# Hand-synchronised Flamingo block: shared-expert down-projection drain moved earlier, ranking matmuls reordered, and filler matmuls added to keep the tensor engine clocked up

A Trainium2 kernel in raw Bass, reviewed for correctness before it was run.

## The reference

~~~python
import numpy as np
import jax
import jax.numpy as jnp
def _softmax(x, axis=-1):
    return jax.nn.softmax(x, axis=axis)
def _gelu(x):
    return jax.nn.gelu(x, approximate=True)
def _silu(x):
    return jax.nn.silu(x)
def _sigmoid(x):
    return jax.nn.sigmoid(x)
def _layernorm(x, axis=-1, eps=1e-05):
    m = jnp.mean(x, axis=axis, keepdims=True)
    v = jnp.var(x, axis=axis, keepdims=True)
    return (x - m) / jnp.sqrt(v + eps)
def _scatter_add(tgt, idx, src, axis=0):
    return tgt.at[idx].add(src)
def _segment_sum(src, seg, n):
    return jax.ops.segment_sum(src, seg, n)
kernel_name = 'mk_flamingo_gated_d1_seqx_r8_34ac9a'
def setup_inputs(seed: int=0):
    np.random.seed(seed)
    _w = jnp.asarray
    def _rec_inputs():
        import jax
        import jax.numpy as jnp
        _rk = jax.random.key(seed)
        x = 0.0003765 + 1 * jax.random.normal(jax.random.fold_in(_rk, 1), (16, 128, 256), jnp.float32)
        _lenS = 128 - jax.random.randint(jax.random.fold_in(_rk, 7), (16,), 0, max(1, 128 // 4) + 1, jnp.int32)
        _lenS2 = 128 - jax.random.randint(jax.random.fold_in(_rk, 8), (16,), 0, max(1, 128 // 4) + 1, jnp.int32)
        _ctx_2048P = jax.random.normal(jax.random.fold_in(_rk, 11), (16, 16, 256), jnp.float32)
        _ctx_2048c = jax.random.dirichlet(jax.random.fold_in(_rk, 511), 0.3 * jnp.ones((16,), jnp.float32), (16, 128))
        _ctx_2048t = jnp.einsum('bsk,bkd->bsd', _ctx_2048c, _ctx_2048P)
        _ctx_2048t = _ctx_2048t * jax.lax.rsqrt(jnp.mean(jnp.square(_ctx_2048t)) + 1e-12) * 0.953939
        ctx_2048 = -0.000292821 + 1.00034 * (_ctx_2048t + 0.3 * jax.random.normal(jax.random.fold_in(_rk, 611), (16, 128, 256), jnp.float32))
        _g = jax.random.normal(jax.random.fold_in(_rk, 9001), (2, 1), jnp.float32)
        _g = jnp.sign(_g) * jnp.maximum(jnp.abs(_g), 1.0) + (_g == 0) * 1.0
        g_xattn = _g[0]
        g_ffn = _g[1]
        return (x, ctx_2048, g_xattn, g_ffn)
    x, ctx_2048, g_xattn, g_ffn = _rec_inputs()
    def _L0_xattn_setup():
        import jax, jax.numpy as jnp
        import numpy as np
        key = jax.random.key(seed)
        k1, k2, k3, k4, k5 = jax.random.split(key, 5)
        B, D_MODEL, L = (2, 128, 256)
        HEAD_DIM = 8
        H = D_MODEL // HEAD_DIM
        return {'k': jax.random.normal(k1, (B, D_MODEL, L), dtype=jnp.float32), 'v': jax.random.normal(k2, (B, D_MODEL, L), dtype=jnp.float32), 'q': jax.random.normal(k3, (B, D_MODEL, L), dtype=jnp.float32), 'ssm_kernel': jax.random.normal(k4, (H, L), dtype=jnp.float32), 'D': jax.random.normal(k5, (H,), dtype=jnp.float32), 'head_dim': HEAD_DIM}
    _L0_xattn_all = _L0_xattn_setup()
    _L0_xattn_in = {k: v for k, v in _L0_xattn_all.items() if k in ('ssm_kernel', 'D')}
    del _L0_xattn_all
    def _L0_ffn_setup():
        import jax, jax.numpy as jnp
        import numpy as np
        B, S, H = (2, 256, 256)
        E, K, F = (32, 4, 176)
        FS = 704
        EPS = 1e-06
        CAP = 128
        key = jax.random.key(seed)
        ks = jax.random.split(key, 10)
        s = 0.02
        return {'hidden_states': jax.random.normal(ks[0], (B, S, H), jnp.float32), 'w_norm': 1.0 + 0.02 * jax.random.normal(ks[1], (H,), jnp.float32), 'w_router': s * jax.random.normal(ks[2], (H, E), jnp.float32), 'w_gate': s * jax.random.normal(ks[3], (E, H, F), jnp.float32), 'w_up': s * jax.random.normal(ks[4], (E, H, F), jnp.float32), 'w_down': s * jax.random.normal(ks[5], (E, F, H), jnp.float32), 'sw_gate': s * jax.random.normal(ks[6], (H, FS), jnp.float32), 'sw_up': s * jax.random.normal(ks[7], (H, FS), jnp.float32), 'sw_down': s * jax.random.normal(ks[8], (FS, H), jnp.float32), 'w_shared_gate': s * jax.random.normal(ks[9], (H, 1), jnp.float32)}
    _L0_ffn_all = _L0_ffn_setup()
    _L0_ffn_in = {k: v for k, v in _L0_ffn_all.items() if k in ('w_norm', 'w_router', 'w_gate', 'w_up', 'w_down', 'sw_gate', 'sw_up', 'sw_down', 'w_shared_gate')}
    del _L0_ffn_all
    return {'x': x, 'ctx_2048': ctx_2048, 'g_xattn': g_xattn, 'g_ffn': g_ffn, 'L0_xattn_ssm_kernel': _L0_xattn_in['ssm_kernel'], 'L0_xattn_D': _L0_xattn_in['D'], 'L0_ffn_w_norm': _L0_ffn_in['w_norm'], 'L0_ffn_w_router': _L0_ffn_in['w_router'], 'L0_ffn_w_gate': _L0_ffn_in['w_gate'], 'L0_ffn_w_up': _L0_ffn_in['w_up'], 'L0_ffn_w_down': _L0_ffn_in['w_down'], 'L0_ffn_sw_gate': _L0_ffn_in['sw_gate'], 'L0_ffn_sw_up': _L0_ffn_in['sw_up'], 'L0_ffn_sw_down': _L0_ffn_in['sw_down'], 'L0_ffn_w_shared_gate': _L0_ffn_in['w_shared_gate']}
def reference(x, ctx_2048, g_xattn, g_ffn, L0_xattn_ssm_kernel, L0_xattn_D, L0_ffn_w_norm, L0_ffn_w_router, L0_ffn_w_gate, L0_ffn_w_up, L0_ffn_w_down, L0_ffn_sw_gate, L0_ffn_sw_up, L0_ffn_sw_down, L0_ffn_w_shared_gate):
    import jax
    import jax.numpy as jnp
    def _L0_xattn_ref(k, v, q, ssm_kernel, D, head_dim):
        import jax, jax.numpy as jnp
        import numpy as np
        B, HD, L = k.shape
        H = HD // head_dim
        fft_size = 2 * L
        k_ = k.reshape(B, H, head_dim, L)
        v_ = v.reshape(B, H, head_dim, L)
        q_ = q.reshape(B, H, head_dim, L)
        kv = jnp.einsum('bhil,bhjl->bijhl', k_, v_)
        kv_f = jnp.fft.rfft(kv, n=fft_size)
        kernel_f = jnp.fft.rfft(ssm_kernel, n=fft_size)
        y = jnp.fft.irfft(kv_f * kernel_f, n=fft_size)[..., :L]
        out = y + kv * D[None, None, None, :, None]
        out = jnp.einsum('bijhl,bhil->bjhl', out, q_)
        out = jnp.transpose(out, (0, 2, 1, 3)).reshape(B, H * head_dim, L)
        return out.astype(k.dtype)
    def _L0_ffn_ref(hidden_states, w_norm, w_router, w_gate, w_up, w_down, sw_gate, sw_up, sw_down, w_shared_gate):
        import jax, jax.numpy as jnp
        import numpy as np
        B, S, H = (2, 256, 256)
        E, K, F = (32, 4, 176)
        FS = 704
        EPS = 1e-06
        CAP = 128
        inp = hidden_states
        xf = inp.astype(jnp.float32)
        var = jnp.mean(xf * xf, axis=-1, keepdims=True)
        x = (w_norm * (xf * jax.lax.rsqrt(var + EPS))).astype(inp.dtype)
        Bq, Sq, Hq = x.shape
        x = x.reshape(-1, Hq)
        T = Bq * Sq
        logits = x @ w_router
        probs = jax.nn.softmax(logits.astype(jnp.float32), axis=-1)
        w_topk, sel = jax.lax.top_k(probs, K)
        w_topk = w_topk.astype(x.dtype)
        flat_e = sel.reshape(-1)
        order = jnp.argsort(flat_e)
        sorted_e = flat_e[order]
        counts = jnp.zeros((E,), jnp.int32).at[flat_e].add(1)
        starts = jnp.cumsum(counts) - counts
        pos = jnp.arange(T * K) - starts[sorted_e]
        tok = order // K
        valid = pos < CAP
        dest = jnp.where(valid, pos, CAP)
        buf = jnp.zeros((E, CAP + 1, Hq), x.dtype).at[sorted_e, dest].set(x[tok])
        buf = buf[:, :CAP]
        g = jnp.einsum('ech,ehf->ecf', buf, w_gate)
        u = jnp.einsum('ech,ehf->ecf', buf, w_up)
        y = jnp.einsum('ecf,efh->ech', jax.nn.silu(g) * u, w_down)
        wv = w_topk.reshape(-1)[order] * valid.astype(x.dtype)
        gath = y[sorted_e, jnp.minimum(pos, CAP - 1)]
        out = jnp.zeros((T, Hq), x.dtype).at[tok].add(gath * wv[:, None])
        sh = jax.nn.silu(x @ sw_gate) * (x @ sw_up) @ sw_down
        sh = jax.nn.sigmoid(x @ w_shared_gate) * sh
        out = out + sh
        return inp + out.reshape(Bq, Sq, Hq)
    x = x + jnp.tanh(g_xattn[0]) * _L0_xattn_ref(ctx_2048, ctx_2048, _layernorm(x, axis=-1), L0_xattn_ssm_kernel, L0_xattn_D, 8)
    x = x + jnp.tanh(g_ffn[0]) * _L0_ffn_ref(_layernorm(x, axis=-1), L0_ffn_w_norm, L0_ffn_w_router, L0_ffn_w_gate, L0_ffn_w_up, L0_ffn_w_down, L0_ffn_sw_gate, L0_ffn_sw_up, L0_ffn_sw_down, L0_ffn_w_shared_gate)
    return x
_drawn_inputs = setup_inputs
def setup_inputs(seed=0):
    import zlib
    import numpy as np
    out = dict(_drawn_inputs(seed))
    spreads = {}
    factors = {'L0_ffn_w_norm': 8.0,
     'L0_ffn_w_router': 8.0,
     'L0_ffn_w_gate': 8.0,
     'L0_ffn_w_up': 8.0,
     'L0_ffn_w_down': 8.0,
     'L0_ffn_sw_gate': 8.0,
     'L0_ffn_sw_up': 8.0,
     'L0_ffn_sw_down': 8.0,
     'L0_ffn_w_shared_gate': 8.0}
    for name, (base, spread) in spreads.items():
        noise = np.random.default_rng([zlib.crc32(name.encode()), seed]).standard_normal(out[name].shape)
        drawn = base * np.exp(spread * noise) if base else spread * noise
        out[name] = jnp.asarray(drawn.astype(out[name].dtype))
    for name, factor in factors.items():
        out[name] = (out[name] * factor).astype(out[name].dtype)
    return out
~~~

## The kernel before

This version passed the check below.

Parts that the change does not touch are left out, as marked.

~~~python
from contextlib import ExitStack
import concourse.bass as bass
from concourse import mybir
F32 = mybir.dt.float32
F32R = mybir.dt.float32r
BF16 = mybir.dt.bfloat16
U32 = mybir.dt.uint32
ALU = mybir.AluOpType
ACT = mybir.ActivationFunctionType
AX = mybir.AxisListType
P = 128
B, S, L = 16, 128, 256
HD = 8
H = S // HD
G, GB = 4, 4
NP_ = H // 2
E, K, F = 32, 4, 176
FC = F // 2
CAP = 128
FS = 704
NF = FS // P
FR = FS - NF * P
NJ = NF + 1
ROW = L + E + 1
NW = E + 2
NR = E + 1
U = 8
ACCR = B * S + CAP
KPAD = 384
KVR = 8
HPARTS = 4
TILES_AT = [[4, 5], [6], [7, 8], [9], [10, 11], [12], [13, 14], [15]]
FAR = 1.0e6
LN_EPS, RMS_EPS = 1e-5, 1e-6
def flamingo_block(nc, x, ctx_in, g_xattn, g_ffn, ssm_kernel, ssm_D, w_norm, w_router, w_gate, w_up,
                   w_down, sw_gate, sw_up, sw_down, w_shared_gate, out):
    scratch_k = nc.dram_tensor("kernel_padded", [H, KPAD], F32).ap()
    buf = nc.dram_tensor("dispatched", [E * CAP, ROW], F32).ap()
    accs = [nc.dram_tensor(f"expert_sum{i}", [ACCR, L], F32).ap() for i in range(2)]
    with ExitStack() as stack:
        def sb(name, shape, dt=F32):
            return stack.enter_context(nc.sbuf_tensor(name, shape, dt))
        def ps(name, shape):
            return stack.enter_context(nc.psum_tensor(name, shape, F32))
        def sem(name):
            return stack.enter_context(nc.semaphore(name))
        x_sb = sb("x_sb", [P, B, L])
        KT, QT, TTN, KVN = 4096, 4096, H * L, KVR * 2 * GB * 2 * 48
        WGU, WD = 2 * 2 * F, 2 * L
        WR = 4
        e_split = [U * WGU, WR * WGU, 2 * 2 * CAP, 2 * 2 * CAP]
        e_rest = [U * WD, U * ROW, 2 * F, 2 * F, 2 * 2 * CAP, U * L]
        ARENA = max(KT + QT + TTN + KVN, sum(e_split) + sum(e_rest))
        with nc.sbuf_tensor("arena", [P, ARENA], F32) as arena:
# ... lines 55 to 61 left out
        TT = arena[:, KT + QT:KT + QT + TTN].rearrange("m (h l) -> m h l", h=H)
# ... lines 63 to 78 left out
        Z = sb("Z", [P, 2, 16, HD, HD])
        oT = sb("oT", [P, 2 * GB, S])
        LO, HI = 0, 1
        def split(name, shape, more=0):
            with nc.sbuf_tensor(name + "_raw", [P, shape[0] * shape[1] + more], F32) as raw:
# ... lines 84 to 102 left out
        lg = sb("lg", [P, GB, NR])
        ident = sb("ident", [P, P])
        flip = sb("flip", [P, P])
        tri = sb("tri", [P, P], BF16)
# ... lines 107 to 134 left out
        M = sb("M", [P, GB, E], BF16)
# ... lines 136 to 144 left out
        Y = ps("Y", [P, 4, 512])
        pg = ps("pg", [P, 512])
        pu = ps("pu", [P, 512])
        pd = ps("pd", [P, 2, L])
        pm = ps("pm", [P, 512])
        down_bank = [pd[:], pg[:].rearrange("p (b l) -> p b l", b=2)]
        tbank = [pg[:], pu[:], pd[:].rearrange("p a l -> p (a l)"), pm[:]]
        Y0 = Y[:, 0:2, :].rearrange("p a (b l) -> p (a b) l", l=L)
        Y1 = Y[:, 2:4, :]
# ... lines 154 to 170 left out
        CREDIT = 2
        AHEAD, AHEAD_G = 4, 5
# ... lines 173 to 180 left out
        TAIL = 2
        def sum_of(u, last):
            return u % 2 if not last or u < U - TAIL else 0
        def added(k):
            return 16 * k + 16
# ... lines 186 to 188 left out
        def _(sp):
# ... lines 190 to 243 left out
            FIRST = 2
# ... lines 245 to 248 left out
            refill(1, range(FIRST))
            def e_step(i, u, last=False):
                if not last or u + FIRST < U:
                    refill(i, [u + FIRST])
                sp.wait_ge(s["e_y"], done(U * i + (u - U)))
# ... lines 254 to 259 left out
            for u in range(U):
                e_step(E // U - 1, u, True)
            sp.wait_ge(add_sem[1], added(ALL1))
            for i in range(2 * G):
# ... lines 264 to 272 left out
        def _(pool):
# ... lines 274 to 279 left out
            pool.sem_inc(s["kp_zero"], 1)
            link(pool.memset(ident[:], 0.0))
            link(pool.affine_select(out=ident[:], in_=ident[:], compare_op=ALU.not_equal, fill=1.0, base=0,
                                    pattern=[[-1, P]], channel_multiplier=1))
            pool.sem_inc(s["ident_ready"], 1)
# ... lines 285 to 304 left out
            link(pool.affine_select(out=tri[:], in_=ones[:], compare_op=ALU.is_gt, fill=0.0, base=0,
                                    pattern=[[1, P]], channel_multiplier=-1))
            link(pool.iota(iota_e[:], pattern=[[1, E]], base=0, channel_multiplier=0, allow_small_or_imprecise_dtypes=True))
            link(pool.iota(slot0[:], pattern=[[CAP, E]], base=0, channel_multiplier=0, allow_small_or_imprecise_dtypes=True))
            link(pool.iota(tok[:], pattern=[[S, B]], base=0, channel_multiplier=1, allow_small_or_imprecise_dtypes=True))
            link(pool.memset(carry[:], 0.0))
            pool.sem_inc(s["consts"], 1)
# ... lines 312 to 379 left out
            for u in range(AHEAD_G):
                low(0, u)
            def add(i, u, first=False, last=False):
                a = sum_of(u, last)
                k = U // 2 * i + u // 2
                if last and u >= U - TAIL:
                    k = U // 2 * i + u - (U - TAIL) // 2
                pool.wait_ge(s["e_yout"], done(U * i + u))
# ... lines 388 to 390 left out
                pool.indirect_dma_start(accs[a], bass.IndirectOffsetOnAxis(ap=ide[:, u:u + 1], axis=0),
                                        ye[:, u, :], None, compute_op=ALU.add, bounds_check=last_row
                                        ).then_inc(add_sem[a], 16)
                if not last or u + AHEAD_G < U:
                    low(i + (u + AHEAD_G) // U, (u + AHEAD_G) % U)
            for u in range(U):
# ... lines 397 to 400 left out
            for u in range(U):
                add(E // U - 1, u, last=True)
        @block.scalar
        def _(act_e):
# ... lines 405 to 482 left out
            def e_xT(e, u):
# ... lines 484 to 488 left out
                ins.then_inc(s["e_xT_high"], 1)
            def e_step(i, u, last=False):
                e = U * i + u
                if not last or u + 1 < U:
                    e_xT(e + 1, (u + 1) % U)
                act_e.wait_ge(s["e_gu"], done(e))
                act_e.wait_ge(s["e_act"], free(e))
                act_e.activation(sge[:, u % 2, :], Y[:, u % 2, 0:F], ACT.Silu).then_inc(s["e_silu"], 1)
                if not last or u + WR - 1 < U:
                    high(i + (u + WR - 1) // U, (u + WR - 1) % U)
            e_xT(0, 0)
# ... lines 500 to 502 left out
            for u in range(U):
                e_step(E // U - 1, u, True)
        @block.vector
        def _(dve):
# ... lines 507 to 533 left out
                if t >= GB:
                    dve.wait_ge(s["tr1_done"], t - GB + 1)
                dve.tensor_scalar(q_st[:, t % GB, :], x_sb[:, t, :], mvq[:, t, 0:1], rq[:, t:t + 1],
                                  ALU.subtract, ALU.mult).then_inc(s["q_ready"], 1)
            q_stats(0)
            for t in range(GB):
                query(t)
            q_stats(1)
            for t in range(GB, 2 * GB):
                query(t)
            for g in range(2, G):
                q_stats(g)
            n0 = link0.n[0]
            def mult(g, p):
                if p >= 2 or not (isinstance(g, int) and g == 0):
                    dve.wait_ge(s["o_ready"], NP_ * g + (p - 1))
                dve.wait_ge(s["conv_done"], NP_ * g + p + 1)
                y = Y[:, 2 * (p % 2):2 * (p % 2) + 2, :].rearrange("l a (e n) -> l (a e) n", n=64)[:, :, 0:48]
                y = y.rearrange("l e (a r t) -> l e a r t", a=3, r=4)
                q = qT[:, bass.ds(g, 1), p].rearrange("l o e i -> l (o e) i")
                qs = [q[:, :, 4 * i:4 * i + 4] for i in range(2)]
                z = Z[:, p % 2]
                dve.tensor_tensor(z[:, :, 0:4, 0:4], y[:, :, 0],
                                  qs[0].rearrange("l e (r t) -> l e r t", r=1).broadcast_to([P, 16, 4, 4]), ALU.mult)
                dve.tensor_tensor(z[:, :, 4:8, 0:4].rearrange("l e t r -> l e r t"), y[:, :, 1],
                                  qs[0].rearrange("l e (r t) -> l e r t", t=1).broadcast_to([P, 16, 4, 4]), ALU.mult)
                dve.tensor_tensor(z[:, :, :, 4:8], y[:, :, 1:3].rearrange("l e a r t -> l e (a r) t"),
                                  qs[1].rearrange("l e (r t) -> l e r t", r=1).broadcast_to([P, 16, 8, 4]), ALU.mult
                                  ).then_inc(s["y_used"], 1)
            def reduce(g, p):
                dve.wait_ge(s["y_used"], NP_ * g + p + 1)
                dve.tensor_reduce(oT[:, :, 2 * HD * p:2 * HD * (p + 1)].rearrange("l e (a j) -> l a e j", a=2),
                                  Z[:, p % 2].rearrange("l (a e) j t -> l a e j t", a=2), AX.X, ALU.add).then_inc(s["o_ready"], 1)
            def act_chunk(gs, j):
                dve.wait_ge(s["silu_done"], s_done(NJ * gs + j))
                if j < NF:
                    dve.wait_ge(s["up_done"], NF * gs + j + 1)
                    ins = dve.tensor_tensor(act_raw[:, j, :], silu_s[:], pu[:], ALU.mult)
                else:
                    ins = dve.tensor_tensor(act_raw[0:FR, j, :], silu_s[P - FR:P, :], pg[P - FR:P, :], ALU.mult)
                ins.then_inc(s["act_ready"], 1)
            def act_low(gs, j):
                w = min(P, FS - j * P)
                dve.wait_ge(s["act_high"], NJ * gs + j + 1)
                dve.tensor_tensor(act[LO][0:w, j, :], act_raw[0:w, j, :], f32(act[HI][0:w, j, :]), ALU.subtract
                                  ).then_inc(s["act_low"], 1)
            def down_evac(gs, half):
                dve.wait_ge(s["down_done"], 2 * gs + half + 1)
                dve.wait_ge(s["base_ready"], gs + 1)
                for b in range(2 * half, 2 * half + 2):
                    ins = dve.scalar_tensor_tensor(out=x_tile(gs, b), in0=down_bank[half][:, b % 2, :], scalar=sgf[:, b:b + 1],
                                                   in1=x_tile(gs, b), op0=ALU.mult, op1=ALU.add)
                ins.then_inc(s["down_used"], 1)
            NL = 23
            def tokens(g, shared, last=False):
                link = chain(n0 + NL * g)
                if shared:
                    act_chunk(g - 1, 3)
                dve.wait_ge(s["oT_done"], g + 1)
                for b in range(GB):
                    ins = dve.scalar_tensor_tensor(out=x_tile(g, b), in0=Y0[:, b, :], scalar=tg[:, 0:1],
                                                   in1=x_tile(g, b), op0=ALU.mult, op1=ALU.add)
                link(ins)
                dve.sem_inc(s["wait_held"], 1)
                for b in range(GB):
                    ins = dve.bn_stats(st6[:, b, :], x_tile(g, b))
                link(ins)
                dve.sem_inc(s["wait_held"], 1)
                for b in range(GB):
                    ins = dve.bn_aggr(mv[:, b, :], st6[:, b, :])
                link(ins)
                dve.tensor_scalar(vs[:, 1], mv[:, :, 1], 1.0 + RMS_EPS, RMS_EPS * LN_EPS, ALU.mult, ALU.add)
                dve.tensor_scalar(vs[:, 0], mv[:, :, 1], LN_EPS, None, ALU.add).then_inc(s["x1_ready"], 1)
                if shared:
                    act_chunk(g - 1, 4)
                dve.wait_ge(disp_sem, 16 * GB * K * g)
                dve.wait_ge(s["powed"], 2 * g + 1)
                for b in range(GB):
                    ins = dve.tensor_scalar(rows[:, b, 0:L], x_tile(g, b), mv[:, b, 0:1], rs[:, 1, b:b + 1],
                                            ALU.subtract, ALU.mult)
                ins.then_inc(s["xn_ready"], 1)
                if shared:
                    act_chunk(g - 1, 5)
                dve.wait_ge(s["powed"], 2 * g + 2)
                link(dve.tensor_scalar(ba[:], rs[:, 0], tg[:, 1:2], None, ALU.mult))
                link(dve.tensor_tensor(bb[:], ba[:], mv[:, :, 0], ALU.mult))
                link(dve.tensor_scalar(bb[:], bb[:], -1.0, None, ALU.mult))
                link(dve.tensor_scalar(ba[:], ba[:], 1.0, None, ALU.add))
                dve.wait_ge(s["xn_ready"], g + 1)
                dve.sem_inc(s["base_coef"], 1)
                for c in range(2):
                    dve.wait_ge(s["xnT_high"], 2 * g + c + 1)
                    dve.scalar_tensor_tensor(out=xnT[LO][:, c], in0=Y1[:, c, :],
                                             scalar=wn[:, c:c + 1], in1=f32(xnT[HI][:, c]),
                                             op0=ALU.mult, op1=ALU.subtract).then_inc(s["xnT_ready"], 1)
                if not last:
                    mult(g + 1, 0)
                dve.wait_ge(s["lg_done"], g + 1)
                link(dve.tensor_copy(lg[:], pm[:].rearrange("p (b n) -> p b n", b=GB)[:, :, 0:NR]))
                dve.sem_inc(s["wait_held"], 1)
                for b in range(GB):
                    ins = dve.max(mx[:, b, :], lg[:, b, 0:E])
                link(ins)
                dve.tensor_scalar(nmx[:], mx[:, :, 0], -1.0, None, ALU.mult).then_inc(s["topk_ready"], 1)
                for b in range(GB):
                    ins = dve.max_index(ix[:, b, :], mx[:, b, :], lg[:, b, 0:E])
                link(ins)
                link(dve.tensor_copy(ixf[:], ix[:]))
                link(dve.tensor_tensor(oh[:], iota_e[:].rearrange("p (a b e) -> p a b e", a=1, b=1).broadcast_to([P, GB, K, E]),
                                       ixf[:, :, 0:K].rearrange("p b (k e) -> p b k e", e=1).broadcast_to([P, GB, K, E]),
                                       ALU.is_equal))
                with nc.allow_low_precision(reason="sums of zeros and at most one 1"):
                    dve.tensor_reduce(M[:], oh[:].rearrange("p b k e -> p b e k"), AX.X, ALU.add).then_inc(s["m_ready"], 1)
                if not last:
                    mult(g + 1, 1)
                dve.wait_ge(s["exp_done"], g + 1)
                link(dve.reciprocal(esum[:], esum[:]))
                link(dve.tensor_scalar(esum[:], esum[:], tg[:, 1:2], None, ALU.mult))
                for b in range(GB):
                    dve.tensor_scalar(rows[:, b, L:L + E], ex[:, b, :], esum[:, b:b + 1], None, ALU.mult)
                    ins = dve.tensor_copy(rows[:, b, L + E:ROW], tok[:, bass.ds(g * GB + b, 1)])
                ins.then_inc(s["rows_ready"], 1)
                dve.wait_ge(s["rank_done"], g + 1)
                link(dve.tensor_tensor(rk[:], pm[:, 0:GB * E].rearrange("p (b e) -> p b e", b=GB),
                                       carry[:].rearrange("p (b e) -> p b e", b=1).broadcast_to([P, GB, E]), ALU.add))
                dve.tensor_tensor(carry[:], carry[:], pm[:, GB * E:(GB + 1) * E], ALU.add)
                link(dve.tensor_scalar(ge[:], rk[:], float(CAP), FAR, ALU.is_ge, ALU.mult))
                link(dve.tensor_tensor(rk[:], rk[:], slot0[:].rearrange("p (b e) -> p b e", b=1).broadcast_to([P, GB, E]), ALU.add))
                link(dve.tensor_tensor(rk[:], rk[:], ge[:], ALU.add))
                link(dve.tensor_tensor(pk[:], oh[:], rk[:].rearrange("p b (k e) -> p b k e", k=1).broadcast_to([P, GB, K, E]), ALU.mult))
                link(dve.tensor_reduce(dst[:], pk[:], AX.X, ALU.add))
                dve.tensor_copy(dsu[:], dst[:].rearrange("p b k -> p (b k)")).then_inc(s["dst_ready"], 1)
                if shared:
                    down_evac(g - 1, 0)
                    down_evac(g - 1, 1)
                link(dve.tensor_scalar(ez[:], ez[:], 1.0, None, ALU.add))
                link(dve.reciprocal(ez[:], ez[:]))
                link(dve.tensor_scalar(sgf[:], ez[:], tg[:, 1:2], None, ALU.mult))
                assert link.n[0] == NL, link.n[0]
            dve.wait_ge(s["consts"], 1)
            dve.wait_ge(s["q_evac"], GB)
            for p in range(NP_):
                mult(0, p)
                if p:
                    reduce(0, p - 1)
                for t in TILES_AT[p]:
                    if t + GB < B:
                        query(t + GB)
            reduce(0, NP_ - 1)
            dve.wait_ge(s["q_evac"], B)
            dve.wait_ge(s["tanh_done"], 1)
            tokens(0, False)
            def group(g, last):
                reduce(g, 0)
                for p in range(2, NP_):
                    mult(g, p)
                    reduce(g, p - 1)
                    if p % 2 == 0:
                        act_chunk(g - 1, p // 2 - 1)
                reduce(g, NP_ - 1)
                tokens(g, True, last)
            def low(i, u):
                dve.wait_ge(s["e_high"], U * i + u + 1)
                dve.tensor_tensor(wgu_low[:, u, 0, :], wgu_raw[:, u, 0, :], f32(wgu_high[:, u % WR, 0, :]), ALU.subtract
                                  ).then_inc(s["e_low0"], 1)
            with dve.Fori(1, G - 1) as g:
                group(g, False)
            group(G - 1, True)
            for j in range(NJ):
                act_chunk(G - 1, j)
                act_low(G - 1, j)
            for n in ("e_act", "e_aT", "e_yout"):
                dve.sem_inc(s[n], CREDIT)
            for u in range(AHEAD - 1):
                low(0, u)
            dve.sem_inc(s["e_xT"], CREDIT)
            def xT_low(e, u):
                dve.wait_ge(s["e_xT_high"], e + 1)
                for c in range(2):
                    ins = dve.scalar_tensor_tensor(out=xeT[LO][:, u % 2, c, :], in0=Y[:, 2 + u % 2, c * P:(c + 1) * P],
                                                   scalar=wn[:, c:c + 1], in1=f32(xeT[HI][:, u % 2, c, :]),
                                                   op0=ALU.mult, op1=ALU.subtract)
                ins.then_inc(s["e_xT"], 1)
            down_evac(G - 1, 0)
            xT_low(0, 0)
            xT_low(1, 1)
            down_evac(G - 1, 1)
            def e_act(e, u):
                dve.wait_ge(s["e_silu"], e + 1)
                dve.wait_ge(s["e_atr"], free(e))
                dve.tensor_tensor(ae[:, u % 2, :], sge[:, u % 2, :], Y[:, u % 2, F:2 * F], ALU.mult).then_inc(s["e_act"], 1)
            def e_aT(e, u):
                dve.wait_ge(s["e_atr"], done(e))
                dve.wait_ge(s["e_y"], free(e))
                dve.tensor_copy(aeT[:, u % 2], (pg, pu)[u % 2][0:FC, 0:2 * CAP].rearrange("f (c n) -> f c n", c=2)
                                ).then_inc(s["e_aT"], 1)
            def e_yout(i, u, first):
                e = U * i + u
                if not first:
                    dve.wait_ge(add_sem[u % 2], added(U // 2 * i + (u // 2 - U // 2)))
                dve.wait_ge(s["e_y"], done(e))
                dve.tensor_copy(ide[:, u:u + 1], xe[:, u, ROW - 1:ROW])
                dve.tensor_scalar(ye[:, u, :], (pd[:, 0, :], pm[:, 0:L])[u % 2], xe[:, u, bass.ds(e + L, 1)], None,
                                  ALU.mult).then_inc(s["e_yout"], 1)
            def e_step(i, u, first=False, last=False):
                e = U * i + u
                if not last or u + 3 < U:
                    xT_low(e + 3, u + 3)
                if not last or u + 2 < U:
                    e_act(e + 2, u + 2)
                if not last or u + 1 < U:
                    e_aT(e + 1, u + 1)
                e_yout(i, u, first)
                if not last or u + AHEAD < U:
                    low(i + (u + AHEAD) // U, (u + AHEAD) % U)
            e_act(0, 0)
            low(0, AHEAD - 1)
            xT_low(2, 2)
            e_act(1, 1)
            e_aT(0, 0)
            for u in range(U):
                e_step(0, u, first=True)
            with dve.Fori(1, E // U - 1) as i:
                for u in range(U):
                    e_step(i, u)
            for u in range(U):
                e_step(E // U - 1, u, last=True)
            def add_sum(i, part, sem_):
                dve.wait_ge(sem_, 16)
                xs = x_sb[:, 2 * i:2 * i + 2, :]
                return dve.tensor_tensor(xs, xs, part[:, i], ALU.add)
            for i in range(2 * G):
                ins = add_sum(i, sum1, facc1[i])
            ins.then_inc(s["sum1_added"], 1)
            dve.wait_ge(s["sum1_added"], 1)
            for i in range(2 * G):
                add_sum(i, sum0, facc0[i]).then_inc(s["fin_add"], 1)
        @block.tensor
        def _(pe):
            pe.wait_ge(s["ident_ready"], 1)
            def input_transposes(t):
                b = t % GB
                pe.wait_ge(ctx_sem[b], 16 * (t // GB + 1))
                pe.wait_ge(s["q_ready"], t + 1)
                if t >= GB:
                    pe.wait_ge(s["q_evac"], t - GB + 1)
                for c in range(2):
                    pe.transpose(tbank[b][:, c * P:(c + 1) * P], ctx_st[:, b, c * P:(c + 1) * P], ident[:])
                for c in range(2):
                    ins = pe.transpose(tbank[b][:, (2 + c) * P:(3 + c) * P], q_st[:, b, c * P:(c + 1) * P], ident[:])
                ins.then_inc(s["tr1_done"], 1)
            for t in range(GB):
                input_transposes(t)
            for n in range(8):
                if n % (8 // HPARTS) == 0:
                    pe.wait_ge(hankel_sem[n // (8 // HPARTS)], 16)
                if n >= 4:
                    pe.wait_ge(s["tt_ready"], n - 3)
                pe.matmul(Y[:, n % 4, :], flip[:], hankel[:, 2 * n:2 * n + 2, :].rearrange("m h l -> m (h l)"),
                          start=True, stop=True).then_inc(s["flip_done"], 1)
            def conv(g, p, first=False):
                pe.wait_ge(s["kv_ready"], NP_ * g + p + 1)
                if p >= 2:
                    pe.wait_ge(s["y_used"], NP_ * g + p - 1)
                elif not first:
                    pe.wait_ge(s["x1_ready"], g) if p == 0 else pe.wait_ge(s["xnT_ready"], 2 * g)
                for hh in range(2):
                    h = 2 * p + hh
                    yv = Y[:, 2 * (p % 2) + hh, :].rearrange("l (c b n) -> l c b n", c=2, b=GB)[:, :, :, 0:48]
                    kvv = kv[:, p % KVR].rearrange("m (c b h) n -> m c b h n", c=2, b=GB)[:, :, :, hh]
                    pe.matmul(yv[:, 0], TT[:, h, 0:P], kvv[:, 0], start=True, stop=True)
                    pe.matmul(yv[:, 1], TT[:, h, P:L], kvv[:, 0], start=True, stop=False)
                    ins = pe.matmul(yv[:, 1], TT[:, h, 0:P], kvv[:, 1], start=False, stop=True)
                ins.then_inc(s["conv_done"], 1)
            PARTS = ((HI, HI), (HI, LO), (LO, HI))
            def split_product(out_, operands):
                n = len(PARTS) * len(operands)
                for k in range(n):
                    if k % len(PARTS) == 0:
                        lhsT, rhs = operands[k // len(PARTS)]()
                    a, b = PARTS[k % len(PARTS)]
                    ins = pe.matmul(out_, lhsT(a), rhs(b), start=(k == 0), stop=(k == n - 1))
                return ins
            def columns(w, c, o):
                return lambda: ((lambda part: w[part][:, c, o:o + P]), (lambda part: xnT[part][:, c, :]))
            def gate_up(gs, j):
                pe.wait_ge(s["silu_done"], s_free(NJ * gs + j))
                pe.wait_ge(s["xnT_ready"], 2 * gs + 2)
                if j == 0:
                    pe.wait_ge(s["act_ready"], s_free(NJ * gs))
                    pe.wait_ge(s["down_used"], s_free(2 * gs))
                first = j * P if j < NF else 2 * NF * P
                split_product(pg[:], [columns(swgu, c, first) for c in range(2)]).then_inc(s["gate_done"], 1)
                if j < NF:
                    pe.wait_ge(s["act_ready"], s_free(NJ * gs + j))
                    split_product(pu[:], [columns(swgu, c, (NF + j) * P) for c in range(2)]).then_inc(s["up_done"], 1)
            def down(gs, half):
                pe.wait_ge(s["act_low"], NJ * gs + NJ - 1)
                if half == 0:
                    pe.wait_ge(s["down_used"], s_free(2 * gs))
                for b in range(2 * half, 2 * half + 2):
                    def chunk(j):
                        if b == 2 * half and j == NJ - 1:
                            pe.wait_ge(s["act_low"], NJ * gs + NJ)
                        w = min(P, FS - j * P)
                        return (lambda part: act[part][0:w, j, b * S:(b + 1) * S]), (lambda part: swd[part][0:w, j, :])
                    ins = split_product(down_bank[half][:, b % 2, :], [lambda j=j: chunk(j) for j in range(NJ)])
                ins.then_inc(s["down_done"], 1)
            def out_tr(g):
                pe.wait_ge(s["o_ready"], NP_ * g + NP_)
                for b in range(GB):
                    for c in range(2):
                        ins = pe.transpose(Y0[:, b, c * P:(c + 1) * P], oT[:, c * GB + b, :], ident[:])
                ins.then_inc(s["oT_done"], 1)
            def xn_transposes(g):
                pe.wait_ge(s["xn_ready"], g + 1)
                for c in range(2):
                    for b in range(GB):
                        ins = pe.transpose(Y1[:, c, b * S:(b + 1) * S], rows[:, b, c:L:2], ident[:])
                    ins.then_inc(s["xn_tr"], 1)
            def logits(g):
                pe.wait_ge(s["xnT_ready"], 2 * g + 2)
                for b in range(GB):
                    ins = split_product(pm[:, b * P:b * P + NW], [
                        lambda c=c: ((lambda part: xnT[part][:, c, b * S:(b + 1) * S]), (lambda part: wr[part][:, c, :]))
                        for c in range(2)])
                ins.then_inc(s["lg_done"], 1)
            def rank(g):
                pe.wait_ge(s["m_ready"], g + 1)
                for b in range(GB):
                    o = pm[:, b * E:(b + 1) * E]
                    pe.matmul(o, tri[:], M[:, b, :], start=True, stop=(b == 0))
                    for a in range(b):
                        pe.matmul(o, ones[:], M[:, a, :], start=False, stop=(a == b - 1))
                for a in range(GB):
                    ins = pe.matmul(pm[:, GB * E:(GB + 1) * E], ones[:], M[:, a, :], start=(a == 0), stop=(a == GB - 1))
                ins.then_inc(s["rank_done"], 1)
            pe.wait_ge(s["tt_ready"], 8)
            for p in range(NP_):
                conv(0, p, True)
                for t in TILES_AT[p]:
                    input_transposes(t)
            pe.wait_ge(s["consts"], 1)
            out_tr(0)
            xn_transposes(0)
            conv(1, 0)
            pe.wait_ge(s["w_low"], 1)
            logits(0)
            conv(1, 1)
            rank(0)
            pe.wait_ge(s["w_low"], 5)
            def group(g, last):
                for p in range(2, NP_):
                    conv(g, p)
                    if p % 2 == 0:
                        gate_up(g - 1, p // 2 - 1)
                gate_up(g - 1, 3)
                out_tr(g)
                for j in range(4, NJ):
                    gate_up(g - 1, j)
                xn_transposes(g)
                if not last:
                    conv(g + 1, 0)
                logits(g)
                if not last:
                    conv(g + 1, 1)
                    rank(g)
                down(g - 1, 0)
                if last:
                    rank(g)
                down(g - 1, 1)
            with pe.Fori(1, G - 1) as g:
                group(g, False)
            group(G - 1, True)
            for j in range(NJ):
                gate_up(G - 1, j)
            down(G - 1, 0)
            for n in ("e_gu", "e_atr", "e_y"):
                pe.sem_inc(s[n], CREDIT)
            def x_tr(e, i, u):
                pe.wait_ge(xe_sem[u], 16 * i + 16)
                pe.wait_ge(s["e_xT"], free(e))
                for c in range(2):
                    ins = pe.transpose(Y[:, 2 + u % 2, c * P:(c + 1) * P], xe[:, u, c:L:2], ident[:])
                ins.then_inc(s["e_tr"], 1)
            def gate_up_e(e, i, u):
                pe.wait_ge(s["e_low0"], e + 1)
                pe.wait_ge(s["e_low1"], e + 1)
                pe.wait_ge(s["e_xT"], done(e))
                pe.wait_ge(s["e_act"], free(e))
                w = (wgu_low[:, u], wgu_high[:, u % WR])
                split_product(Y[:, u % 2, 0:2 * F],
                              [lambda c=c: ((lambda part: xeT[part][:, u % 2, c, :]), (lambda part: w[part][:, c, :]))
                               for c in range(2)]).then_inc(s["e_gu"], 1)
            def a_tr(e, u):
                pe.wait_ge(s["e_act"], done(e))
                pe.wait_ge(s["e_aT"], free(e))
                for c in range(2):
                    ins = pe.transpose((pg, pu)[u % 2][0:FC, c * CAP:(c + 1) * CAP], ae[:, u % 2, c:F:2], ident[:])
                ins.then_inc(s["e_atr"], 1)
            def down_e(e, i, u):
                pe.wait_ge(wd_sem[u], 16 * i + 16)
                pe.wait_ge(s["e_aT"], done(e))
                pe.wait_ge(s["e_yout"], free(e))
                for c in range(2):
                    ins = pe.matmul((pd[:, 0, :], pm[:, 0:L])[u % 2], aeT[:, u % 2, c, :], wd[0:FC, u, c, :],
                                    start=(c == 0), stop=(c == 1))
                ins.then_inc(s["e_y"], 1)
            def at(i, u):
                return U * i + u, i + u // U, u % U
            def e_step(i, u, last):
                for ahead, part in ((3, x_tr), (2, gate_up_e)):
                    if not last or u + ahead < U:
                        part(*at(i, u + ahead))
                if not last or u + 1 < U:
                    a_tr(at(i, u + 1)[0], (u + 1) % U)
                down_e(*at(i, u))
            x_tr(*at(0, 0))
            x_tr(*at(0, 1))
            gate_up_e(*at(0, 0))
            down(G - 1, 1)
            x_tr(*at(0, 2))
            gate_up_e(*at(0, 1))
            pe.wait_ge(s["down_used"], s_done(2 * G - 1))
            a_tr(0, 0)
            with pe.Fori(0, E // U - 1) as i:
                for u in range(U):
                    e_step(i, u, False)
            for u in range(U):
                e_step(E // U - 1, u, True)
_INS = ['x', 'ctx_2048', 'g_xattn', 'g_ffn', 'L0_xattn_ssm_kernel', 'L0_xattn_D', 'L0_ffn_w_norm', 'L0_ffn_w_router',
        'L0_ffn_w_gate', 'L0_ffn_w_up', 'L0_ffn_w_down', 'L0_ffn_sw_gate', 'L0_ffn_sw_up', 'L0_ffn_sw_down',
        'L0_ffn_w_shared_gate']
def kernel(**inputs):
    import numpy as _np
    import concourse.bacc as _bacc
    from concourse import mybir as _mybir
    from concourse.bass_utils import run_bass_kernel_spmd as _run
    nc = _bacc.Bacc("TRN2", target_bir_lowering=False, num_devices=1)
    arrays, args = {}, []
    for name in _INS:
        a = _np.ascontiguousarray(inputs[name])
        arrays[f"in_{name}_dram"] = a
        args.append(nc.dram_tensor(f"in_{name}_dram", a.shape, _mybir.dt.from_np(a.dtype), kind="ExternalInput").ap())
    args.append(nc.dram_tensor("out_0_dram", (B, S, L), F32, kind="ExternalOutput").ap())
    flamingo_block(nc, *args)
    r = _run(nc, [arrays], core_ids=[0])
    return r.results[0]["out_0_dram"]
~~~

## The change

The change shortens the token phase of each group. The first half of the previous group's shared down projection is now drained by the vector engine before the softmax scaling, and `rank(g)` always follows `down(g - 1, 0)`, so the two engines overlap better. A helper `keep_warm(n)` issues identity matmuls into the last 128 columns of `pm` while the tensor engine would otherwise wait for the normalised rows. The aim is that the transposes and logits after the wait run at the full clock.

~~~diff
--- before.py
+++ after.py
@@ -645,8 +645,10 @@
                 with nc.allow_low_precision(reason="sums of zeros and at most one 1"):
                     dve.tensor_reduce(M[:], oh[:].rearrange("p b k e -> p b e k"), AX.X, ALU.add).then_inc(s["m_ready"], 1)
                 if not last:
                     mult(g + 1, 1)
+                if shared:
+                    down_evac(g - 1, 0)
                 dve.wait_ge(s["exp_done"], g + 1)
                 link(dve.reciprocal(esum[:], esum[:]))
                 link(dve.tensor_scalar(esum[:], esum[:], tg[:, 1:2], None, ALU.mult))
                 for b in range(GB):
@@ -663,9 +665,8 @@
                 link(dve.tensor_tensor(pk[:], oh[:], rk[:].rearrange("p b (k e) -> p b k e", k=1).broadcast_to([P, GB, K, E]), ALU.mult))
                 link(dve.tensor_reduce(dst[:], pk[:], AX.X, ALU.add))
                 dve.tensor_copy(dsu[:], dst[:].rearrange("p b k -> p (b k)")).then_inc(s["dst_ready"], 1)
                 if shared:
-                    down_evac(g - 1, 0)
                     down_evac(g - 1, 1)
                 link(dve.tensor_scalar(ez[:], ez[:], 1.0, None, ALU.add))
                 link(dve.reciprocal(ez[:], ez[:]))
                 link(dve.tensor_scalar(sgf[:], ez[:], tg[:, 1:2], None, ALU.mult))
@@ -844,8 +845,11 @@
                 for b in range(GB):
                     for c in range(2):
                         ins = pe.transpose(Y0[:, b, c * P:(c + 1) * P], oT[:, c * GB + b, :], ident[:])
                 ins.then_inc(s["oT_done"], 1)
+            def keep_warm(n):
+                for _ in range(n):
+                    pe.matmul(pm[:, 3 * P:], ident[:], ident[:], start=True, stop=True)
             def xn_transposes(g):
                 pe.wait_ge(s["xn_ready"], g + 1)
                 for c in range(2):
                     for b in range(GB):
@@ -874,8 +878,9 @@
                 for t in TILES_AT[p]:
                     input_transposes(t)
             pe.wait_ge(s["consts"], 1)
             out_tr(0)
+            keep_warm(24)
             xn_transposes(0)
             conv(1, 0)
             pe.wait_ge(s["w_low"], 1)
             logits(0)
@@ -890,18 +895,18 @@
                 gate_up(g - 1, 3)
                 out_tr(g)
                 for j in range(4, NJ):
                     gate_up(g - 1, j)
+                keep_warm(12)
                 xn_transposes(g)
                 if not last:
                     conv(g + 1, 0)
+                keep_warm(0)
                 logits(g)
                 if not last:
                     conv(g + 1, 1)
-                    rank(g)
                 down(g - 1, 0)
-                if last:
-                    rank(g)
+                rank(g)
                 down(g - 1, 1)
             with pe.Fori(1, G - 1) as g:
                 group(g, False)
             group(G - 1, True)
~~~

## The check

The check is the build for the chip, then a run in the instruction-level simulator with its race detector on. The run must end, and the outputs must be finite and agree with the reference within bounds. The ways it can end:

A. it passes
B. a data race: two accesses to the same memory (SBUF, PSUM or DRAM) that nothing orders, a PSUM bank conflict among them
C. a semaphore race: a wait that different increments can meet, or an increment or clear that is not ordered with a wait and can change what the wait sees
D. deadlock or hang: instructions wait on each other for ever, whether the build finds the cycle, the simulator stops, or the run times out
E. NaN or inf turns up in an output or on the way
F. wrong values: finite, but they differ from the reference by more than the check allows
G. a read of memory that was never written or still holds another tile's data, or an access out of bounds
H. the build refuses the kernel: no space, an operand or instruction that the hardware rules do not allow, or a check of the builder such as low-precision accumulation
I. the chip stops the program with an error

## The review, before the run

**Moved `down_evac(g - 1, 0)`.**
- It waits for `down_done >= 2*(g-1)+1`, which `down(g-1, 0)` supplies. The tensor engine reaches that after `conv(g+1, 1)`, and the vector engine passes `mult(g + 1, 1)` before waiting, so the two orders agree.
- `down` needs `act_low`, whose input `act_chunk(g - 1, 5)` comes earlier in `tokens`.
- `sgf` for g-1 was written at the end of `tokens(g-1)` and is rewritten only after `down_evac(g - 1, 1)`.
- `base_ready >= g` is still waited for.
- The `down_used` increments keep their number and order. `down_evac` uses no `link`, so `NL = 23` holds.

**Reordered `rank(g)`.**
- It waits for `m_ready`, incremented before the moved drain, so there is no cycle through the vector engine.
- The old last group already ran `down(…, 0)`, `rank`, `down(…, 1)`. That shows the other engines tolerate this order, unless a hidden Pool or scalar line differs by group.
- `rank` writes `pm`, while the two halves of `down` write `pd` and `pg`. No accumulation group is open across them in one bank.

**`keep_warm(12)` in `group`.**
- It writes `pm[:, 384:512]`. The last readers of `pm` before it are the vector engine's `rk` and `carry` operations in `tokens(g-1)`.
- `out_tr(g)` waits for `o_ready >= 8g+8`, incremented by `reduce(g, 7)`, later in the same vector queue. This is ordered.
- `logits(g)` then overwrites the columns it needs with `start=True`, and `lg` copies only `0:NR` of each 128. Values are safe.
- `keep_warm(0)` emits nothing.

**`keep_warm(24)` after `out_tr(0)`.** This is the place that deserves the least trust.
- `pm` is also `tbank[3]`. `input_transposes(15)` has b = 3 and fills all 512 columns. The second half of the query lands at `(2 + c) * P` with c = 1, which is 384:512, exactly the columns that `keep_warm` writes.
- Tile 15 is transposed after `conv(0, 7)`, since `TILES_AT[7]` is `[14, 15]`. Its reader signals `q_evac`.
- That reader must be the scalar engine. The vector engine's loop there contains only `mult`, `reduce` and `query`, and the Trainium skill's PSUM page says GpSimd cannot access PSUM.

What the tensor engine has observed when it reaches `keep_warm(24)`:
- `input_transposes(15)` waited for `q_evac >= 12`, which covers tile 11, the previous user of this bank.
- `consts` cannot imply tile 15. The vector engine waits for it before `mult(0, 0)`, long before tile 15 is transposed.
- `out_tr(0)` waits for `o_ready >= 8`. That comes from `reduce(0, 7)`, which depends on `mult(0, 7)` and `conv_done >= 8`, all independent of tile 15.
- The vector engine executes `dve.wait_ge(s["q_evac"], B)` only after `reduce(0, NP_ - 1)` has been issued, so its `o_ready` increment does not carry that knowledge.

In the old code the first write to `pm` after tile 15 was `logits(0)`. It sat behind `xn_ready >= 1`, which follows the vector engine's `q_evac >= 16`. The new matmuls come before `xn_transposes(0)` and its wait, so they escape that chain.

A tensor-engine write and a scalar-engine read of the same PSUM bytes are therefore unordered. The skill's PSUM page treats the bank and quadrant as the unit of collision, so choosing other columns of `pm` would not help.

By likely timing the read finishes first: `mult(0, 7)`, two reduces and eight transposes pass before the fillers. Values may well come out right, so the detector rather than the comparison should report it. A `pe.wait_ge(s["q_evac"], B)` before the fillers would close it.

**Numerics and build.** Identity by identity in float32 is finite. A 128-column output fits the bank.

Chances: A 14%, B 75%, C 2%, D 5%, E 0.5%, F 1.5%, G 1%, H 0.5%, I 0.5%.

Forecast: B.

## The result

The version failed with a data race.

~~~text
PsumBankConflict: PSUM bank conflict (core 0): PE WRITE(pm) and the earlier Activation READ(pm) both use PSUM bank 7, partitions 0-31, and nothing orders them: the earlier instruction is Activation instruction #42 and engine PE is only synchronized with Activation instructions through #34. Two engines may not access one 2048-byte PSUM bank within the same 32-partition quadrant at the same time, reads included and whether or not their bytes overlap (here partitions 0-127 on Activation and 0-127 on PE): the bank is one single-ported RAM per partition and the hardware does not arbitrate. On trn2 the NEFF runs to completion and NRT reports TRAINIUM_NC_ERROR_TYPE_PSUM_COLLISION (NRT_EXEC_COMPLETED_WITH_ERR, code 1004), a colliding read can return corrupted data and a colliding Activation or DVE write is mostly dropped; measured for every pairing of a PE write, an Activation read or write and a DVE read or write in one block, clean across quadrants and across banks. Order the two with a semaphore wait, or put them on different banks. (neuron-cc's scheduler fences such pairs, in a pass concourse does not run; Tile serializes the accesses to each PSUM bank.)
Prior Instruction I-1076 : ACT Activation out=[dt.float32@arena_set+7192:[[19144, 128], [32, 2], [64, 16], [1, 8]]] in=[dt.float32@pm_set+256:[[512, 128], [1, 256]], 0, 1, 0] func=ActivationFunctionType.Copy  update:S[q_evac]++1
Current Instruction I-3074 :  PE Matmult out=[dt.float32@pm_set+384:[[512, 128], [1, 128]]] in=[dt.float32@ident_set:[[128, 128], [1, 128]], dt.float32@ident_set:[[128, 128], [1, 128]]] start_tensor_calc=True stop_tensor_calc=True tile_size=(128, 128) tile_position=(0, 0) 
~~~

## The repair

A later version passed the same check. Against the failing version:

~~~diff
--- before.py
+++ after.py
@@ -842,19 +842,19 @@
                 ins.then_inc(s["down_done"], 1)
             def out_tr(g):
                 pe.wait_ge(s["o_ready"], NP_ * g + NP_)
                 for b in range(GB):
                     for c in range(2):
                         ins = pe.transpose(Y0[:, b, c * P:(c + 1) * P], oT[:, c * GB + b, :], ident[:])
                 ins.then_inc(s["oT_done"], 1)
             def keep_warm(n):
                 for _ in range(n):
-                    pe.matmul(pm[:, 3 * P:], ident[:], ident[:], start=True, stop=True)
+                    pe.matmul(Y1[:, 1, 3 * P:], ident[:], ident[:], start=True, stop=True)
             def xn_transposes(g):
                 pe.wait_ge(s["xn_ready"], g + 1)
                 for c in range(2):
                     for b in range(GB):
                         ins = pe.transpose(Y1[:, c, b * S:(b + 1) * S], rows[:, b, c:L:2], ident[:])
                     ins.then_inc(s["xn_tr"], 1)
             def logits(g):
                 pe.wait_ge(s["xnT_ready"], 2 * g + 2)
                 for b in range(GB):
@@ -873,19 +873,19 @@
                     ins = pe.matmul(pm[:, GB * E:(GB + 1) * E], ones[:], M[:, a, :], start=(a == 0), stop=(a == GB - 1))
                 ins.then_inc(s["rank_done"], 1)
             pe.wait_ge(s["tt_ready"], 8)
             for p in range(NP_):
                 conv(0, p, True)
                 for t in TILES_AT[p]:
                     input_transposes(t)
             pe.wait_ge(s["consts"], 1)
             out_tr(0)
-            keep_warm(24)
+            keep_warm(0)
             xn_transposes(0)
             conv(1, 0)
             pe.wait_ge(s["w_low"], 1)
             logits(0)
             conv(1, 1)
             rank(0)
             pe.wait_ge(s["w_low"], 5)
             def group(g, last):
                 for p in range(2, NP_):
~~~

## Which parts matter

Each of these was run through the same check:

- only the part of the repair at lines 851 to 851 (from `pe.matmul(pm[:, 3 * P:], ident[:], ident[:], start=True, stop=True)`) of the failing version: passed the check
- only the part of the repair at lines 882 to 882 (from `keep_warm(24)`) of the failing version: passed the check

## Why

**The fault.** `keep_warm` writes `pe.matmul(pm[:, 3 * P:], ident[:], ident[:], start=True, stop=True)`, and the prologue calls `keep_warm(24)` between `out_tr(0)` and `xn_transposes(0)`. At that point `pm` may still hold an input tile that the scalar engine has not finished reading.

`pm` is the fourth entry of `tbank`, so `input_transposes(t)` uses it for t = 3, 7, 11 and 15. Tile 15 is transposed last, after `conv(0, 7)`, because `TILES_AT[7]` is `[15]`. Its query half fills columns 256 to 511. The tool names the reader: an Activation Copy from `pm_set+256` over 256 columns, which ends with `update:S[q_evac]++1`. The matmul writes 128 columns at `pm_set+384`, so the two share bytes as well as a bank.

**What the tensor engine knows at the fillers.**
- `input_transposes(15)` waited for `q_evac` at 15 - 4 + 1 = 12, which covers the reads through tile 11 and not tile 15.
- `consts` was waited for by the vector engine before `mult(0, 0)`, so it cannot depend on tile 15.
- `out_tr(0)` waits for `o_ready >= 8`. The last increment comes from `reduce(0, NP_ - 1)`, and the vector engine issues that before `dve.wait_ge(s["q_evac"], B)`.

Nothing there covers tile 15's read. The tool says the same: the read is Activation instruction #42 and PE is synchronised only through #34. The gap of eight fits two Activation instructions for each of four tiles, but the scalar engine's lines are left out, so that count is an inference.

Before the change, the first write to `pm` after tile 15 was `logits(0)`. It follows `xn_transposes(0)`, whose `xn_ready >= 1` comes from `tokens(0, False)`, after the vector engine has waited for `q_evac` to reach 16. The fillers were placed ahead of that wait.

**The repair.** It has two parts, and each alone passed the check.
- Retargeting to `Y1[:, 1, 3 * P:]` moves the fillers to the fourth bank of `Y`. Its last reader before them is `mult(0, 7)`. `reduce(0, 7)` waits for that through `y_used`, and `out_tr(0)` waits for the reduce through `o_ready`. `xn_transposes` later overwrites those columns. This is a real ordering, and it holds with the 24 fillers kept.
- `keep_warm(0)` in the prologue emits nothing, so the first `pm` write after tile 15 is again `logits(0)`. This also removes the fault, at the price of the prologue's fillers.

Neither part merely silences the detector. Since either is enough, the full repair does more than correctness needs.

**What has no part in it.** The moved `down_evac(g - 1, 0)` and the reordered `rank(g)` remain in the full repair and in both partial ones, all of which pass. The second part alone leaves `keep_warm(12)` writing `pm` in `group` and passes, so the fillers there were already ordered.

**Not settled.** A `pe.wait_ge(s["q_evac"], B)` before `keep_warm(24)` should also cure it (not run). Whether the values would have come out right is not shown, and neither is any gain in speed.

## On a chip

It can do harm if the scalar engine is late: the Trainium skill's page "PSUM — Partial Sum Buffer" says the hardware does not arbitrate two engines on one bank and quadrant, so if the two accesses meet, the run can end with status 1004 and the read may return wrong data, as the tool message also states. The bytes overlap too, so a filler that lands before the read would replace half of tile 15's transposed query with an identity block. Whether the two would meet in time is not shown: the eight transposes of `out_tr(0)` stand between tile 15's transposes and the fillers in the tensor engine's queue, but `mult(0, 7)` and the two reduces need only `conv(0, 7)`, which comes before tile 15's transposes, and may run beside them.

## The review in hindsight

The review was right on the letter, the place and the mechanism. The deciding step was to recognise `pm` as `tbank[3]` and then test each wait that stands before `keep_warm(24)`: "`input_transposes(15)` waited for `q_evac >= 12`, which covers tile 11". It paired this with the observation that the vector engine waits for `q_evac` at `B` only after issuing `reduce(0, NP_ - 1)`.

The reader's engine was found by elimination, since the scalar lines are left out, and the tool names Activation. The review misquoted `TILES_AT[7]`, which is `[15]`; tile 14 belongs to `TILES_AT[6]`. The slip is harmless, because tile 15 is still transposed after `conv(0, 7)`. The list of waits omitted `kv_ready`, on which `conv(0, 7)` waits. The omission is harmless, because that wait precedes tile 15's transposes in the tensor engine's own queue and so cannot cover a read of their result.

The review also cleared the fillers in `group` and the two reordered pieces. The run with only `keep_warm(24)` altered passes with all of them in place.

## What to carry to other kernels

Filler work whose result nobody reads is still a PSUM write, and it needs the same ordering against other engines' accesses to the bank as any other write. When an instruction is placed ahead of an existing wait, list every alias of its bank, find the last access by each other engine, read or write, and check that a wait already passed covers that exact access. Here `Y1` after `o_ready` met that test and `pm` did not. Check also that nothing still needs the bytes overwritten and that the bank's next user is ordered after the fillers, as `xn_transposes` is here by the tensor engine's own queue.
